# A change to a kernel

A Trainium2 kernel in raw Bass. Each change is traced through the code before it is run; then its result is given, and at the end why.

## The inputs

The reference program's inputs, by name, type and shape:

~~~text
x: float32 [64, 64, 128]
ctx_1024: float32 [64, 64, 128]
g_xattn: float32 [1]
g_ffn: float32 [1]
L0_ffn_shared_w1: float32 [512, 128]
L0_ffn_shared_w2: float32 [128, 512]
L0_ffn_experts_w1: float32 [8, 512, 128]
L0_ffn_experts_w2: float32 [8, 128, 512]
L0_ffn_gate_w: float32 [8, 128]
~~~

## The kernel

This version passes the check below. Parts that the changes do not touch are left out, as marked.

~~~python
import concourse.bass as bass
from concourse import mybir
from contextlib import ExitStack
def flamingo_gated_moe(nc, xP, ctxT, g_both, sw1T, sw2T, w1T, w2T, gateT, outP):
    f32 = mybir.dt.float32
    bf16 = mybir.dt.bfloat16
    i32 = mybir.dt.int32
    u32 = mybir.dt.uint32
    ALU = mybir.AluOpType
    ACT = mybir.ActivationFunctionType
    AX = mybir.AxisListType.X
    ds = bass.ds
    P = 128
    S = 64
    D = 128
    T = xP.shape[1]
    H = sw1T.shape[1]
    E = w1T.shape[1] // H
    STRIP = gateT.shape[1]
    K = 2
    TILES = T // P
    HC = H // P
    G = 4
    GROUPS = TILES // G
    GW = G * D
    GS = G * S
    EPS = 1e-5
# ... lines 28 to 34 left out
    SEGMENTS = KINDS * E
# ... lines 36 to 58 left out
    POWERS2 = 4
    LAST = GROUPS - 1
    LATE = LAST - 1
# ... lines 62 to 79 left out
    LOADS = ((0, 1), (1, 2), (2, 4), (4, 6), (6, 8))
    load_of = [next(i for i, (a, b) in enumerate(LOADS) if a <= g < b) for g in range(GROUPS)]
    stack = ExitStack()
    with stack:
# ... lines 84 to 87 left out
        x_dram = nc.dram_tensor("expert_rows", ((E + 1) * REGION, ROW), f32, kind="Internal").ap()
        y_dram = nc.dram_tensor("y_rows", (K * T + PADS * P, D), f32, kind="Internal").ap()
        y_by_token = [y_dram[k * T:(k + 1) * T, :].rearrange("(p c) d -> p (c d)", p=P) for k in range(K)]
        xres = sb("xres", [P, T])
        kT = sb("kT", [D, T])
        nT = sb("nT", [D, T])
        n = sb("n", [P, TILES, ROW])
        pad = sb("pad", [P, PADS, ROW])
        sw1 = sb("sw1", [D, H])
        sw2 = sb("sw2", [P, HC * D])
        w2 = sb("w2", [P, E * HC * D])
        w1_ring = sb("w1_ring", [D, W_RING, H])
        gT = sb("gT", [D, STRIP])
        strips = sb("strips", [P, P])
        ident = sb("ident", [P, P])
        mask = sb("mask", [P, S])
        ident_b = sb("ident_b", [P, P], bf16)
        ident_s = sb("ident_s", [P, G, S], bf16)
        before = sb("before", [P, P], bf16)
# ... lines 107 to 114 left out
        tanh_g = sb("tanh_g", [P, 2])
        stats = sb("stats", [P, 2, 2, G, 6])
        mv = sb("mv", [P, GROUPS + 3, 2, G, 2])
        var_eps = sb("var_eps", [P, GROUPS + 3, 2, G])
        rstd = sb("rstd", [P, GROUPS + 3, 2, G])
        shift = sb("shift", [P, GROUPS + 3, 2, G])
        neg_mean = sb("neg_mean", [P, GROUPS + 3, 2, G])
        half_bits = sb("half_bits", [P, 2, 2, G], i32)
        square = sb("square", [P, 2, 2, G])
        minus_half = sb("minus_half", [P, G])
# ... lines 125 to 128 left out
        sT = sb("sT", [P, 2, HC, GW])
        pick = sb("pick", [P, GROUPS, G, K, E])
# ... lines 131 to 135 left out
        slot = sb("slot", [P, TILES, K], i32)
        second_at = sb("second_at", [P, (GROUPS - GB) * G])
        offset_at = sb("offset_at", [P, (GROUPS - GB) * G, E])
        offset = sb("offset", [P, (GROUPS - GB) * G])
# ... lines 140 to 147 left out
        rows = sb("rows", [P, SEGMENTS])
# ... lines 149 to 166 left out
        gate = sb("gate", [P, USED])
        dest = sb("dest", [P, USED], i32)
        x_ring = sb("x_ring", [P, X_RING, ROW])
        xT = sb("xT", [D, X_SETS, SET * P])
        hT = sb("hT", [P, H_SLOTS, H])
# ... lines 172 to 177 stand in the diff
        ps_logit, ps_pos = bank[3][:, 3 * P:3 * P + G * STRIP], bank[3][:, G * E:(1 + PARTS) * G * E]
        ps_strips = bank[2][:, 0:P]
        ps_gc = bank[3][:, (1 + PARTS) * G * E:(1 + PARTS) * G * E + E]
        ps_early = bank[3][:, (1 + PARTS) * G * E + E:(1 + PARTS) * G * E + 2 * E]
        ps_so, ps_sup = [bank[4], bank[7]] * (LATE // 2) + [bank[0]], [bank[5], bank[6]]
        ps_last_sup, ps_last_so = [bank[1], bank[2], bank[5], bank[6]], [bank[1], bank[2]]
        ps_x = bank[0]
        shared = kT
        second_rows = [nT[:, g * GW:(g + 1) * GW] for g in range(LAST)] + [q[:, 0]]
# ... lines 187 to 191 left out
        x_in = [sem(f"x_in{i}") for i in range(len(LOADS))]
        ctx_in = [sem(f"ctx_in{i}") for i in range(len(LOADS))]
        sw_in = sem("sw_in")
        sw2_in = sem("sw2_in")
        w2_in = sem("w2_in")
        tanh_done = sem("tanh_done")
        s_psum = sem("s_psum")
        scores_done = sem("scores_done")
        scores_copied = sem("scores_copied")
        warm_ready = sem("warm_ready")
        stats1_part = sem("stats1_part")
        stats1_done = sem("stats1_done")
        shift1_done = sem("shift1_done")
        q_done = sem("q_done")
        attn_psum = sem("attn_psum")
        x1_done = sem("x1_done")
        stats2_part = sem("stats2_part")
        stats2_done = sem("stats2_done")
        rstd2_done = sem("rstd2_done")
        shift2_done = sem("shift2_done")
        pairs_done = sem("pairs_done")
        n_done = sem("n_done")
        nT_psum = sem("nT_psum")
        nT_done = sem("nT_done")
# ... lines 216 to 233 left out
        sup_psum = sem("sup_psum")
# ... lines 235 to 247 left out
        y_loaded = [[sem(f"y_loaded{k}_{g}") for g in range(GROUPS)] for k in range(K)]
        last_y_loaded = [sem(f"last_y_loaded{half}") for half in range(2)]
# ... lines 250 to 254 left out
        def at_least(eng, semaphore, value):
            if value > 0:
                eng.wait_ge(semaphore, value)
# ... lines 258 to 261 left out
        def ps_up(b):
            return bank[bank_of(b, UP_BANKS)]
        def ps_y(b):
            return bank[bank_of(b, Y_BANKS)][:, 0:D]
        def group(g):
            return slice(g * GW, (g + 1) * GW)
        def tile(g, t):
            return slice(g * GW + t * D, g * GW + (t + 1) * D)
        def half_cols(half):
# ... lines 271 to 278 stand in the diff
            return max((a for a in range(g) if ps_s[a] is ps_s[g]), default=None)
        def first(g):
            return g, 1
        def second(g):
            return g + 2, 0
        block = stack.enter_context(nc.Block())
        @block.sync
        def _(sp):
            def load_tokens(i):
                a, b = LOADS[i]
                sp.dma_start(xres[:, a * GW:b * GW], xP[:, a * GW:b * GW]).then_inc(x_in[i], 16)
# ... lines 290 to 295 left out
            sp.wait_ge(x_in[1], 16)
            load_tokens(2)
            sp.dma_start(sw1[:, :], sw1T).then_inc(sw_in, 16)
# ... lines 299 to 303 left out
            for half in range(2):
                cols = slice(half * E * H // 2, (half + 1) * E * H // 2)
                sp.dma_start(w2[:, cols], w2T[:, cols]).then_inc(w2_in, 16)
# ... lines 307 to 315 left out
            def load_w1(i):
# ... lines 317 to 322 left out
                at_least(sp, up_psum, last_with(first_of(i - W_RING)) + 1 if i >= W_RING else 0)
                sp.dma_start(w1_ring[:, slot_w], w1T[:, ds(at, H)]).then_inc(w1_in[slot_w], 16)
            def load_x(s):
                at_least(sp, xT_psum, s - X_SETS + 1)
                at_least(sp, gap_done, s - X_SETS + 1)
# ... lines 328 to 337 left out
            def store(g):
                sp.wait_ge(out_done, g + 1)
                sp.dma_start(outP[:, group(g)], xres[:, group(g)]).then_inc(stored, 16)
# ... lines 341 to 350 left out
            early_y = [(k, g) for g in range(GB) for k in range(K)] + [(0, g) for g in range(GB, GROUPS)]
# ... lines 352 to 380 left out
            sp.dma_start(second_rows[LAST][:, half_cols(0)], y_by_token[1][:, last_cols(0)]).then_inc(last_y_loaded[0], 16)
            for g in range(GC, LAST):
                load_y(1, g)
            for g in range(GC, LAST):
                store(g)
            sp.wait_ge(last_added, 2)
            sp.dma_start(outP[:, last_cols(1)], xres[:, last_cols(1)]).then_inc(stored, 16)
            sp.wait_ge(stored, 16 * (GROUPS + 1))
        @block.gpsimd
        def _(pool):
            step = [0]
            def chained(instruction):
                step[0] += 1
                instruction.then_inc(pool_steps, 1)
                pool.wait_ge(pool_steps, step[0])
            chained(pool.memset(minus_half[:, :], -0.5))
            chained(pool.memset(ident[:, :], 0.0))
            chained(pool.affine_select(out=ident[:, :], in_=ident[:, :], compare_op=ALU.not_equal, fill=1.0,
# ... lines 399 to 403 left out
            for half in range(P // S):
                chained(pool.affine_select(out=ident_s[:, :, :], in_=ident_s[:, :, :], compare_op=ALU.not_equal, fill=1.0,
                                           base=-half * S, pattern=[[0, G], [-1, S]], channel_multiplier=1))
            chained(pool.memset(mask[:, :], 1.0))
            chained(pool.affine_select(out=mask[:, :], in_=mask[:, :], compare_op=ALU.is_ge, fill=0.0,
                                       base=S, pattern=[[1, S]], channel_multiplier=-1))
# ... lines 410 to 425 stand in the diff
                                           base=0, pattern=[[1, P]], channel_multiplier=-1))
                chained(pool.memset(ones[:, :], 1.0))
                chained(pool.affine_select(out=not_before[:, :], in_=ones[:, :], compare_op=ALU.is_ge, fill=0.0,
                                           base=0, pattern=[[-1, P]], channel_multiplier=1))
                chained(pool.iota(n[:, :, ID], pattern=[[1, TILES]], base=0, channel_multiplier=TILES,
# ... lines 431 to 443 left out
                chained(pool.iota(pad[:, :, ID], pattern=[[P, PADS]], base=K * T, channel_multiplier=1,
                                  allow_small_or_imprecise_dtypes=True))
                pool.memset(unused[:, 0:1], 0.0).then_inc(consts_ready, 1)
            def scatter_x(g, t, k):
                i = g * G + t
# ... lines 449 to 458 stand in the diff
            norm2(1)
            for g in range(GROUPS):
                pool.wait_ge(slots_done, g + 1)
                for i, (t, k) in enumerate([(t, k) for t in range(G) for k in range(K if g < GB else 1)]):
                    scatter_x(g, t, k)
                    if (g, i) == (0, 1):
                        norm2(2)
                    elif (g, i) == (0, 6):
                        norm2(3)
            later = [(g, t) for g in range(GB, GROUPS) for t in range(G)]
# ... lines 469 to 474 left out
            for b in range(USED):
                scatter_y(b)
                if b == 0:
                    pool.wait_ge(slots_done, GROUPS + 1)
# ... lines 479 to 482 left out
        def _(act):
            act.dma_start(kT[:, 0:GW], ctxT[:, 0:GW]).then_inc(ctx_in[0], 16)
            act.dma_start(kT[:, GW:2 * GW], ctxT[:, GW:2 * GW]).then_inc(ctx_in[1], 16)
            act.dma_start(tanh_g[:, :], g_both).then_inc(g_in, 16)
            act.dma_start(gT[:, :], gateT).then_inc(gT_in, 16)
# ... lines 488 to 505 stand in the diff
                    act.activation(n[:, g * G + t, 0:D], xres[:, tile(g, t)], ACT.Identity,
                                   bias=shift[:, slot, kind, t:t + 1], scale=rstd[:, slot, kind, t:t + 1]).then_inc(n_done, 1)
# ... lines 508 to 515 stand in the diff
                at_least(act, logit_psum, g)
                act.activation(strips[:, :], ps_strips, ACT.Copy).then_inc(strips_done, 1)
            def shared_silu(i):
                g = i // HC
                act.wait_ge(sup_psum, i + 1)
                at_least(act, sdown_done, g - 1)
                act.activation(sT[:, g % 2, i % HC], ps_sup[i % 2][:, :], ACT.Silu).then_inc(sT_done, 1)
            def copy_shared(g):
                act.wait_ge(sdown_done, g + 1)
                act.activation(shared[:, group(g)], ps_so[g][:, :], ACT.Copy, scale=tanh_g[:, 1:2]).then_inc(shared_out, 1)
            def tanh_gates():
                act.wait_ge(g_in, 16)
                act.activation(tanh_g[:, :], tanh_g[:, :], ACT.Tanh).then_inc(tanh_done, 1)
                act.wait_ge(tanh_done, 1)
                act.activation(half_g[:, :], tanh_g[:, 1:2], ACT.Copy, scale=0.5).then_inc(tanh_done, 1)
                act.wait_ge(tanh_done, 2)
            centre_and_scale(0, 0)
            centre_and_scale(0, 1)
            tanh_gates()
            centre_and_scale(1, 0)
# ... lines 536 to 542 stand in the diff
            shared_silu(0)
            copy_scores(4)
            centre_and_scale(3, 0)
            copy_scores(5)
            shared_silu(1)
            shared_silu(2)
# ... lines 549 to 552 left out
            evacuate_nT(1)
# ... lines 554 to 562 left out
            evacuate_nT(2)
# ... lines 564 to 572 left out
            evacuate_nT(3)
# ... lines 574 to 584 left out
            evacuate_nT(4)
# ... lines 586 to 594 left out
            evacuate_nT(5)
# ... lines 596 to 601 left out
            evacuate_nT(6)
# ... lines 603 to 608 left out
            evacuate_nT(7)
# ... lines 610 to 616 left out
            def set_gates(s):
                act.wait_ge(gap_done, s + 1)
                cols = slice(sets[s][0], last_of(s))
                act.activation(tanh_gap[:, cols], gap[:, cols], ACT.Tanh, scale=0.5).then_inc(gate_done, 1)
                act.wait_ge(gate_done, 2 * s + 1)
                act.activation(gate[:, cols], tanh_gap[:, cols], ACT.Identity, bias=half_g[:, :], scale=half_g[:, :])\
                    .then_inc(gate_done, 1)
            def silu(b):
                act.wait_ge(up_psum, b + 1)
                at_least(act, y_psum, last_with(b - H_SLOTS) + 1 if b >= H_SLOTS else 0)
                act.activation(hT[:, b % H_SLOTS], ps_up(b)[:, :], ACT.Silu).then_inc(hT_done, 1)
            def evacuate_y(b):
                act.wait_ge(y_psum, b + 1)
                at_least(act, scattered[b % Y_RING], 16 * (b // Y_RING))
                act.wait_ge(gate_done, 2 * (set_of[b] + 1))
                act.activation(y[:, b % Y_RING], ps_y(b), ACT.Copy, scale=gate[:, b:b + 1]).then_inc(y_done, 1)
# ... lines 633 to 640 left out
            act.wait_ge(sdown_done, LAST - 1)
            for c in range(HC):
                act.wait_ge(sup_psum, HC * LAST + c + 1)
                act.activation(sT[:, LAST % 2, c], ps_last_sup[c][:, :], ACT.Silu).then_inc(sT_done, 1)
            for j in range(Y_RING):
                act.wait_ge(scattered[j], 16 * len(range(j, USED, Y_RING)))
            act.dma_start(second_rows[LAST][:, half_cols(1)], y_by_token[1][:, last_cols(1)]).then_inc(last_y_loaded[1], 16)
            act.wait_ge(last_added, 1)
            act.dma_start(outP[:, last_cols(0)], xres[:, last_cols(0)]).then_inc(stored, 16)
        @block.vector
        def _(dve):
            step = [0]
            def chained(instruction):
                step[0] += 1
                instruction.then_inc(route, 1)
                dve.wait_ge(route, step[0])
            def mean_variance(g, slot_kind, which, part_done):
                slot, kind = slot_kind
                for t in range(G):
                    dve.bn_stats(stats[:, which, g % 2, t, :], xres[:, tile(g, t)]).then_inc(part_done, 1)
                dve.wait_ge(part_done, G * (2 * g + 1))
# ... lines 662 to 671 stand in the diff
                if g < GROUPS // 2:
                    for_power(first(g)).then_inc(stats1_done, 1)
            def norms(slots, kinds):
                out, var = rstd[:, slots, kinds], var_eps[:, slots, kinds]
                bits, sq = half_bits[:, :, kinds], square[:, :, kinds]
                chained(dve.tensor_scalar(var, mv[:, slots, kinds, :, 1], EPS, None, ALU.add))
                chained(dve.tensor_scalar(bits, var.bitcast(i32), 1, None, ALU.logical_shift_right))
                chained(dve.tensor_scalar(out.bitcast(i32), bits, -1.0, float(0x5f3759df), ALU.mult, ALU.add))
                for _ in range(3):
                    chained(dve.tensor_tensor(sq, out, out, ALU.mult))
                    chained(dve.scalar_tensor_tensor(out=sq, in0=sq, scalar=-0.5, in1=var, op0=ALU.mult, op1=ALU.mult))
                    chained(dve.scalar_tensor_tensor(out=out, in0=sq, scalar=1.5, in1=out, op0=ALU.add, op1=ALU.mult))
                return dve.scalar_tensor_tensor(out=shift[:, slots, kinds], in0=mv[:, slots, kinds, :, 0], scalar=-1.0,
                                                in1=out, op0=ALU.mult, op1=ALU.mult)
            def mask_scores(g):
                if g == 0:
                    dve.wait_ge(consts_ready, 1)
                if g in COPIED:
                    dve.wait_ge(scores_copied, COPIED.index(g) + 1)
                else:
                    dve.wait_ge(s_psum, g + 1)
                from_ = masked(g) if g in COPIED else ps_s[g][:, 0:GS]
# ... lines 694 to 706 stand in the diff
            def add_shared(g):
                dve.wait_ge(shared_out, g + 1)
                dve.tensor_tensor(xres[:, group(g)], xres[:, group(g)], shared[:, group(g)], ALU.add).then_inc(shared_done, 1)
            def choose(g):
                tiles = slice(g * G, (g + 1) * G)
# ... lines 712 to 726 left out
                if g < GB:
                    chained(dve.tensor_tensor(to_add[:, 0:E, 1:].rearrange("p e t -> p t e"), pick[:, g, :, 0], pick[:, g, :, 1],
                                              ALU.add))
# ... lines 730 to 732 left out
                dve.tensor_tensor_scan(so_far[:, 0:apart].rearrange("p e t -> p (e t)"),
                                       restart[:, 0:apart].rearrange("p e t -> p (e t)"),
                                       to_add[:, 0:apart].rearrange("p e t -> p (e t)"), 0.0, ALU.mult, ALU.add)\
                    .then_inc(so_far_done, 1)
            def place(g):
                tiles = slice(g * G, (g + 1) * G)
# ... lines 739 to 745 left out
                if g < GB:
                    dve.tensor_tensor(placed[:, :, :, :], pick[:, g], at.unsqueeze(2).to_broadcast([P, G, K, E]), ALU.mult)\
                        .then_inc(pos_read, 1)
                else:
                    dve.tensor_tensor(placed[:, :, :, :].rearrange("p t k e -> p t (k e)"),
                                      pick[:, g].rearrange("p t k e -> p t (k e)"), at, ALU.mult).then_inc(pos_read, 1)
                dve.wait_ge(pos_read, g + 1)
                if g < GB:
                    dve.tensor_reduce(slot[:, tiles, :], placed[:, :, :, :], AX, ALU.max).then_inc(slots_done, 1)
                else:
                    dve.tensor_reduce(slot[:, tiles, 0], placed[:, :, 0, :], AX, ALU.max).then_inc(slots_done, 1)
# ... lines 757 to 761 left out
            def place_second():
                chained(dve.tensor_tensor(offset_at[:, :, :], pick[:, GB:, :, 1, :].rearrange("p g t e -> p (g t) e"),
                                          count[:, 0:E].unsqueeze(1).to_broadcast([P, (GROUPS - GB) * G, E]), ALU.mult))
                chained(dve.tensor_reduce(offset[:, :], offset_at[:, :, :], AX, ALU.add))
                dve.tensor_tensor(slot[:, GB * G:, 1], second_at[:, :], offset[:, :], ALU.add).then_inc(slots_done, 1)
            def whole_blocks(segments, shift):
                chained(dve.tensor_scalar(rows_i[:, segments], rows_i[:, segments], shift, shift, ALU.logical_shift_right,
                                          ALU.logical_shift_left))
                chained(dve.tensor_copy(rows[:, segments], rows_i[:, segments]))
            def look_up(lo, hi, segments, moved):
# ... lines 772 to 776 left out
                chained(dve.tensor_tensor(as_table(steps), as_table(passed),
                                          expert_step[:, 0:segments].unsqueeze(1).to_broadcast([P, used, segments]), ALU.mult))
                chained(dve.tensor_reduce(expert_of[:, lo:hi], as_table(steps), AX, ALU.add))
                chained(dve.tensor_tensor(as_table(gained), as_table(passed)[0:1],
                                          gain[0:1, 0:segments].unsqueeze(1).to_broadcast([1, used, segments]), ALU.mult))
                chained(dve.tensor_reduce(row_f[:, lo:hi], as_table(gained), AX, ALU.add))
                if moved is None:
                    chained(dve.tensor_tensor(row_at[:, lo:hi], row_f[:, lo:hi], block_start[0:1, lo:hi], ALU.add))
                else:
                    chained(dve.scalar_tensor_tensor(out=row_at[:, lo:hi], in0=row_f[:, lo:hi], scalar=moved,
                                                     in1=block_start[0:1, lo:hi], op0=ALU.add, op1=ALU.add))
                dve.tensor_scalar(weight_at[:, lo:hi], expert_of[0:1, lo:hi], float(E - 1), float(H), ALU.min, ALU.mult)\
                    .then_inc(tables_done, 1)
            def tables_early():
                dve.wait_ge(consts_ready, 3)
                chained(dve.tensor_copy(rows_i[:, 0:E], count_early[:, :]))
                whole_blocks(slice(0, E), P_SHIFT + 1)
                chained(dve.tensor_scalar(gain[:, 0:E], rows[:, 0:E], -1.0, float(REGION), ALU.mult, ALU.add))
                chained(dve.tensor_tensor_scan(upto[:, 0:E], ones_s[:, 0:E], rows[:, 0:E], 0.0, ALU.mult, ALU.add))
                look_up(0, EARLY, E, None)
            def early_rows():
                chained(dve.tensor_scalar(capped[:, 1:], upto[:, 0:E], float(EARLY * P), None, ALU.min))
                chained(dve.tensor_tensor(taken[:, :], capped[:, 1:], capped[:, 0:E], ALU.subtract))
                chained(dve.tensor_scalar(base[:, :], taken[:, 0:1], -float(EARLY * P), None, ALU.add))
                chained(dve.tensor_tensor(starts[:, 0:E], region_row[:, 0:E], taken[:, :], ALU.add))
            def tables_full():
                chained(dve.tensor_copy(rows_i[:, 0:E], count[:, 0:E]))
                whole_blocks(slice(0, E), P_SHIFT + 1)
                chained(dve.tensor_tensor(length[:, 0:E], rows[:, 0:E], taken[:, :], ALU.subtract))
                chained(dve.tensor_tensor(gain[:, 0:E - 1], starts[:, 1:E], starts[:, 0:E - 1], ALU.subtract))
                chained(dve.tensor_tensor(gain[:, 0:E - 1], gain[:, 0:E - 1], length[:, 0:E - 1], ALU.subtract))
                chained(dve.tensor_tensor_scan(upto[:, 0:E], ones_s[:, 0:E], length[:, 0:E], float(EARLY * P), ALU.mult, ALU.add))
                look_up(EARLY, FULL, E, base[0:1, :])
            def region_ends():
                first, total = slice(0, E), slice(2 * E, 3 * E)
                chained(dve.tensor_copy(until[:, first], count[:, 0:E]))
                chained(dve.tensor_tensor(until[:, E:2 * E], count[:, 0:E], count_gc[:, :], ALU.add))
                chained(dve.tensor_tensor(until[:, total], count[:, 0:E], count[:, E:], ALU.add))
                dve.tensor_tensor(end_row[:, :], until[0:1, total], region_row[0:1, 0:E], ALU.add).then_inc(end_row_done, 1)
            def tables_rest():
                chained(dve.tensor_scalar(rows_i[:, E:], until[:, :], float(P - 1), None, ALU.add))
                whole_blocks(slice(E, SEGMENTS), P_SHIFT)
                chained(dve.tensor_tensor(length[:, E:], rows[:, E:], rows[:, 0:SEGMENTS - E], ALU.subtract))
                chained(dve.tensor_tensor(starts[:, E:SEGMENTS], region_row[:, :], rows[:, 0:SEGMENTS - E], ALU.add))
                chained(dve.tensor_tensor(gain[:, :], starts[:, 1:], starts[:, 0:SEGMENTS], ALU.subtract))
                chained(dve.tensor_tensor(gain[:, :], gain[:, :], length[:, :], ALU.subtract))
                chained(dve.tensor_tensor_scan(upto[:, :], ones_s[:, :], length[:, :], float(EARLY * P), ALU.mult, ALU.add))
# ... lines 824 to 828 left out
            dve.memset(ones_s[:, :], 1.0)
            dve.memset(starts[:, SEGMENTS:], float(E * REGION))
            dve.memset(capped[:, 0:1], 0.0)
            dve.memset(expert_step[:, :], 1.0)
            chained(dve.memset(pad[:, :, :], 0.0))
# ... lines 834 to 846 stand in the diff
            mask_scores(3)
            statistics2(1)
            statistics1(4)
            choose(0)
            residual(2)
            place(0)
            statistics2(2)
            mask_scores(4)
            statistics1(5)
            mask_scores(5)
            norms(slice(4, 6), slice(1, 2)).then_inc(pairs_done, 1)
            mask_scores(6)
            residual(3)
            mask_scores(7)
            statistics2(3)
            statistics1(6)
            residual(4)
            choose(1)
            place(1)
            residual(5)
            statistics2(4)
            statistics2(5)
            statistics1(7)
            norms(slice(6, 8), slice(0, 2)).then_inc(pairs_done, 1)
            choose(2)
            place(2)
            residual(6)
            statistics2(6)
            choose(3)
            residual(7)
            place(3)
            statistics2(7)
            choose(4)
            norms(slice(8, 10), slice(0, 1)).then_inc(pairs_done, 1)
# ... lines 881 to 886 left out
            def copy_xT(s):
                blocks = len(sets[s])
                dve.wait_ge(xT_psum, s + 1)
                at_least(dve, up_psum, last_of(s - X_SETS) if s >= X_SETS else 0)
                dve.tensor_copy(xT[:, s % X_SETS, 0:blocks * P], ps_x[:, 0:blocks * P]).then_inc(xT_done, 1)
            def gate_gaps(s):
                blocks = len(sets[s])
                cols = slice(sets[s][0], last_of(s))
                ring = slice(s % X_SETS * SET, s % X_SETS * SET + blocks)
                chained(dve.tensor_tensor(is_second[:, cols], x_ring[:, ring, AT + 1].bitcast(u32), expert_of[:, cols], ALU.is_equal))
                chained(dve.tensor_tensor(margin[:, cols], x_ring[:, ring, TOP], x_ring[:, ring, TOP + 1], ALU.subtract))
                chained(dve.scalar_tensor_tensor(out=dest[:, cols], in0=is_second[:, cols], scalar=float(T),
                                                 in1=x_ring[:, ring, ID], op0=ALU.mult, op1=ALU.add))
                chained(dve.tensor_scalar(side[:, cols], is_second[:, cols], -2.0, 1.0, ALU.mult, ALU.add))
                dve.tensor_tensor(gap[:, cols], side[:, cols], margin[:, cols], ALU.mult).then_inc(gap_done, 1)
            def add_first(g):
                dve.wait_ge(y_loaded[0][g], 16)
                dve.tensor_tensor(xres[:, group(g)], xres[:, group(g)], kT[:, group(g)], ALU.add).then_inc(half_done, 1)
            def add_second(g):
                dve.wait_ge(half_done, g + 1)
                dve.wait_ge(y_loaded[1][g], 16)
                dve.tensor_tensor(xres[:, group(g)], xres[:, group(g)], second_rows[g], ALU.add).then_inc(out_done, 1)
            choose(LAST)
            copy_xT(0)
            place(LAST)
# ... lines 912 to 931 left out
            def add_last_half(half):
                cols = last_cols(half)
                dve.wait_ge(last_y_loaded[half], 16)
                dve.wait_ge(half_done, GROUPS + half)
                dve.tensor_tensor(xres[:, cols], xres[:, cols], second_rows[LAST][:, half_cols(half)], ALU.add)\
                    .then_inc(half_done, 1)
            def add_last_shared(half):
                cols = last_cols(half)
                dve.wait_ge(half_done, GROUPS + 1 + half)
                dve.wait_ge(sdown_done, GROUPS + half)
                dve.scalar_tensor_tensor(out=xres[:, cols], in0=ps_last_so[half][:, half_cols(half)], scalar=tanh_g[:, 1:2],
                                         in1=xres[:, cols], op0=ALU.mult, op1=ALU.add).then_inc(last_added, 1)
            def add_late():
                dve.wait_ge(half_done, LATE + 1)
                dve.wait_ge(y_loaded[1][LATE], 16)
                dve.tensor_tensor(xres[:, group(LATE)], xres[:, group(LATE)], second_rows[LATE], ALU.add)\
                    .then_inc(late_summed, 1)
            def add_late_shared():
                dve.wait_ge(late_summed, 1)
                dve.wait_ge(sdown_done, LATE + 1)
                dve.scalar_tensor_tensor(out=xres[:, group(LATE)], in0=ps_so[LATE][:, :], scalar=tanh_g[:, 1:2],
                                         in1=xres[:, group(LATE)], op0=ALU.mult, op1=ALU.add).then_inc(out_done, 1)
            for g in range(GB, GROUPS):
# ... lines 955 to 964 left out
        def _(pe):
            def score(g):
                pe.wait_ge(ctx_in[load_of[g]], 16)
# ... lines 968 to 971 left out
                elif scored_in_bank_of(g) is not None:
                    pe.wait_ge(scores_done, scored_in_bank_of(g) + 1)
                pe.matmul(ps_s[g][:, 0:GS], ident_b[:, :], ident_s[:, :, :].rearrange("p t d -> p (t d)"), start=True, stop=False,
                          skip_group_check=True)
                for t in range(G):
                    for half in range(P // S):
                        at = g * GW + t * P + half * S
                        k_s = kT[:, at:at + S]
                        last = pe.matmul(ps_s[g][half * S:(half + 1) * S, t * S:(t + 1) * S], k_s, k_s, start=False,
                                         stop=(t == G - 1), skip_group_check=True)
# ... lines 982 to 1006 stand in the diff
            def logits(g):
                pe.wait_ge(strips_done, g + 1)
                at_least(pe, pos_read, g)
                pe.transpose(ps_logit, strips[:, :], ident[:, :]).then_inc(logit_psum, 1)
            def positions(g):
# ... lines 1012 to 1019 left out
                last = pe.matmul(out, ones[:, :], share, start=False, stop=True)
                if g == GB - 1:
                    last = pe.matmul(ps_early, ones[:, :], so_far[:, 0:E, G], start=True, stop=True)
                if g == GC - 1:
                    last = pe.matmul(ps_gc, ones[:, :], so_far[:, E:, G], start=True, stop=True)
                last.then_inc(pos_psum, 1)
            def counts():
                pe.wait_ge(pos_read, GROUPS)
# ... lines 1028 to 1041 stand in the diff
                if (g, t) == (0, 0):
                    pe.wait_ge(sw2_in, 16)
                    pe.wait_ge(scores_done, 2)
                if (g, t) == (1, 0):
                    pe.wait_ge(scores_done, 8)
                at_least(pe, shared_out, g - 1)
                for c in range(HC):
                    last = pe.matmul(ps_so[g][:, cols], sT[:, g % 2, c, cols], sw2[:, c * D:(c + 1) * D],
                                     start=(c == 0), stop=(c == HC - 1))
                if t == G - 1:
                    last.then_inc(sdown_done, 1)
            def keep_warm(times):
                for _ in range(times):
                    pe.matmul(ps_warm[:, :], warm[:, 0:P], warm[:, :], start=True, stop=True)
            pe.wait_ge(warm_ready, 1)
            keep_warm(8)
            score(0)
            score(1)
# ... lines 1060 to 1072 stand in the diff
            shared_up(2)
            positions(0)
            score(6)
            shared_up(3)
            score(7)
            shared_down(0, 0)
# ... lines 1079 to 1083 left out
            shared_up(4)
            logits(1)
            shared_up(5)
            shared_down(0, 3)
            transpose_n(2)
            shared_up(6)
            apply_scores(4)
            shared_up(7)
# ... lines 1092 to 1095 left out
            shared_up(8)
            shared_up(9)
            shared_down(1, 1)
            logits(2)
            shared_up(10)
            shared_down(1, 2)
            transpose_n(3)
            shared_up(11)
# ... lines 1104 to 1106 left out
            shared_up(12)
            shared_up(13)
            apply_scores(6)
            positions(2)
            shared_up(14)
# ... lines 1112 to 1117 left out
            shared_up(15)
            logit_strips(4)
            positions(3)
            shared_up(16)
            shared_down(3, 0)
            shared_up(17)
            logits(4)
            shared_up(18)
# ... lines 1126 to 1128 left out
            shared_up(19)
# ... lines 1130 to 1132 left out
            shared_up(20)
            shared_up(21)
# ... lines 1135 to 1138 left out
            shared_up(22)
            shared_up(23)
# ... lines 1141 to 1143 left out
            shared_up(24)
            logits(6)
            shared_down(4, 3)
            shared_up(25)
# ... lines 1148 to 1150 left out
            def transpose_rows(s):
                if s == 0:
                    pe.wait_ge(scores_done, GROUPS)
                at_least(pe, xT_done, s)
                for i, b in enumerate(sets[s]):
# ... lines 1156 to 1158 left out
                    last = pe.transpose(ps_x[:, i * P:(i + 1) * P], x_ring[:, j, 0:D], ident[:, :])
                last.then_inc(xT_psum, 1)
            weight_reg = [pe.alloc_register(f"pe_weight{i}") for i in range(4)]
            def set_weights(b):
                pe.reg_load(weight_reg[b % 4], weight_at[0:1, b:b + 1])
            def up(b):
                s = set_of[b]
                w = weights_of(b)
                pe.wait_ge(xT_done, s + 1)
                pe.wait_ge(w1_in[w % W_RING], 16 * (w // W_RING + 1))
# ... lines 1169 to 1177 stand in the diff
                width = 2 * P if b < FULL else P
                for j in range(H // width):
                    c = (b % 2) * (HC // 2) + j if b < FULL else j
                    last = pe.matmul(ps_up(b)[:, j * width:(j + 1) * width],
                                     w1_ring[:, w % W_RING, c * P:(c + 1) * P],
                                     xT[:, s % X_SETS, i * P:i * P + width], start=True, stop=True)
                last.then_inc(up_psum, 1)
            def hidden(b, c):
                if b < FULL:
                    at = (c % (HC // 2)) * 2 * P + (b % 2) * P
                    return hT[:, (b - b % 2 + c // (HC // 2)) % H_SLOTS, at:at + P]
                return hT[:, b % H_SLOTS, c * P:(c + 1) * P]
            def down(b):
# ... lines 1191 to 1194 left out
                elif bank_of(b, Y_BANKS) == 3:
# ... lines 1196 to 1198 left out
                for c in range(HC):
                    last = pe.matmul(ps_y(b), hidden(b, c), w2[:, ds(at + c * D, D)],
                                     start=(c == 0), stop=(c == HC - 1))
                last.then_inc(y_psum, 1)
            positions(6)
            logit_strips(7)
            shared_up(26)
# ... lines 1206 to 1209 left out
            shared_up(27)
# ... lines 1211 to 1232 left out
            for c in range(HC):
                pe.matmul(ps_last_sup[c][:, :], sw1[:, c * P:(c + 1) * P], nT[:, group(LAST)], start=True, stop=True)\
                    .then_inc(sup_psum, 1)
# ... lines 1236 to 1238 left out
            for t in range(G):
                half = t // (G // 2)
                cols = slice(t * P, (t + 1) * P)
                for c in range(HC):
                    if t == 0:
                        pe.wait_ge(sT_done, HC * LAST + c + 1)
                    last = pe.matmul(ps_last_so[half][:, cols], sT[:, LAST % 2, c, cols], sw2[:, c * D:(c + 1) * D],
                                     start=(c == 0), stop=(c == HC - 1))
                if t % (G // 2) == G // 2 - 1:
                    last.then_inc(sdown_done, 1)
def kernel(**inputs):
# ... lines 1250 to 1252 left out
    P = 128
    x = np.asarray(inputs["x"])
    B, S, D = x.shape
    T = B * S
    w1, w2 = np.asarray(inputs["L0_ffn_experts_w1"]), np.asarray(inputs["L0_ffn_experts_w2"])
    sw1, sw2 = np.asarray(inputs["L0_ffn_shared_w1"]), np.asarray(inputs["L0_ffn_shared_w2"])
    E, H, _ = w1.shape
    laid_out = {
        "xP": x.reshape(T // P, P, D).transpose(1, 0, 2).reshape(P, T),
        "ctxT": np.asarray(inputs["ctx_1024"]).reshape(T, D).T,
        "g_both": np.broadcast_to(np.stack([np.asarray(inputs["g_xattn"])[0], np.asarray(inputs["g_ffn"])[0]]), (P, 2)),
        "sw1T": sw1.T,
        "sw2T": sw2.reshape(D, H // P, P).transpose(2, 1, 0).reshape(P, H),
        "w1T": w1.transpose(2, 0, 1).reshape(D, E * H),
        "w2T": w2.reshape(E, D, H // P, P).transpose(3, 0, 2, 1).reshape(P, E * H),
# ... lines 1268 to 1279 left out
~~~

## The check

Each version is built for the chip and then run in the instruction-level simulator with its race detector on. The run must end, and the outputs must be finite and agree with the reference within bounds. A version can fail by a data race, a semaphore race, a deadlock, NaN or inf, wrong values, a read of memory that it has not written, or a refusal by the build. The simulator fills memory that was never written with NaN and refuses most reads of bytes that still belong to an earlier tile. The race detector takes semaphore waits and drains, with what follows from them, as order. Queue order serves between TensorE's matmuls and transposes, except in the row-tile case below; on another engine it does not order a compute instruction's write after an earlier compute instruction's read, whatever the distance. It also counts as data races, when nothing orders them, two engines on one PSUM bank and 32-partition quadrant, reads included; two matmuls from different row tiles of one tiling mode into one bank and quadrant; and two Pool instructions in which different Q7 cores both read or both write the same 16 partitions, the cores being counted from each operand's start partition. A wait on an engine's compute instruction covers its earlier compute instructions. Most reads of SBUF or PSUM bytes last written under another tensor's name are refused, padding included.

## Change 1, to the kernel above

~~~diff
--- before.py
+++ after.py
@@ -172,6 +172,7 @@
         y = sb("y", [P, Y_RING, D])
         bank = [stack.enter_context(nc.psum_tensor(f"bank{i}", [P, 512], f32)) for i in range(8)]
         ps_q, ps_n = bank[1], bank[2]
+        ps_first_q, ps_first_n = [bank[1], bank[6]], [bank[2], bank[3]]
         ps_s = [bank[0], bank[4], bank[7], bank[5], bank[0], bank[7], bank[0], bank[7]]
         COPIED = (4, 5)
         ps_warm = bank[3]
@@ -271,8 +272,12 @@
             return slice(half * GW // 2, (half + 1) * GW // 2)
         def last_cols(half):
             return slice(LAST * GW + half * GW // 2, LAST * GW + (half + 1) * GW // 2)
-        def in_range(g):
-            return 0 <= g < GROUPS
+        def steps_to(g):
+            return g + 2
+        def tiles_of(half):
+            return range(half * G // 2, (half + 1) * G // 2)
+        def norms_of(half):
+            return slice(half * G // 2, (half + 1) * G // 2)
         def masked(g):
             return scores[:, g] if g < 2 else hT[:, g - 2, 0:GS]
         def scored_in_bank_of(g):
@@ -410,16 +415,23 @@
             chained(pool.affine_select(out=mask[0:S, :], in_=mask[0:S, :], compare_op=ALU.is_ge, fill=0.0,
                                        base=0, pattern=[[1, S]], channel_multiplier=-1))
             pool.memset(unused[:, 0:1], 0.0).then_inc(consts_ready, 1)
-            def norm(slot_kind, done):
+            def norm(slot_kind, some, done):
                 slot, kind = slot_kind
-                chained(pool.tensor_tensor(rstd[:, slot, kind], var_eps[:, slot, kind], minus_half[:, :], ALU.pow))
-                pool.tensor_tensor(shift[:, slot, kind], neg_mean[:, slot, kind], rstd[:, slot, kind], ALU.mult).then_inc(done, 1)
+                chained(pool.tensor_tensor(rstd[:, slot, kind, some], var_eps[:, slot, kind, some], minus_half[:, some], ALU.pow))
+                pool.tensor_tensor(shift[:, slot, kind, some], neg_mean[:, slot, kind, some], rstd[:, slot, kind, some],
+                                   ALU.mult).then_inc(done, 1)
+            def norm1_half(half):
+                pool.wait_ge(stats1_done, half + 1)
+                norm(first(0), norms_of(half), shift1_done)
+            def norm2_half(half):
+                pool.wait_ge(stats2_done, half + 1)
+                norm(second(0), norms_of(half), shift2_done)
             def norm1(g):
-                pool.wait_ge(stats1_done, g + 1)
-                norm(first(g), shift1_done)
+                pool.wait_ge(stats1_done, steps_to(g))
+                norm(first(g), slice(0, G), shift1_done)
             def norm2(g):
-                pool.wait_ge(stats2_done, g + 1)
-                norm(second(g), shift2_done)
+                pool.wait_ge(stats2_done, steps_to(g))
+                norm(second(g), slice(0, G), shift2_done)
             def routing_constants():
                 chained(pool.memset(before[:, :], 1.0))
                 chained(pool.affine_select(out=before[:, :], in_=before[:, :], compare_op=ALU.is_gt, fill=0.0,
@@ -449,10 +461,12 @@
                 pool.indirect_dma_start(out=x_dram[:, :],
                                         out_offset=bass.IndirectOffsetOnAxis(ap=slot[:, i, k:k + 1], axis=0),
                                         in_=n[:, i, :], in_offset=None).then_inc(x_scattered[stage_of(g, k)], 16)
-            norm1(0)
+            norm1_half(0)
+            norm1_half(1)
             norm1(1)
+            norm2_half(0)
+            norm2_half(1)
             routing_constants()
-            norm2(0)
             norm1(2)
             norm1(3)
             block_constants()
@@ -488,18 +502,23 @@
             act.preload_act_table(ACT.Silu)
             def centre_and_scale(g, half):
                 slot, kind = first(g)
-                if g < GROUPS // 2:
-                    act.wait_ge(shift1_done, g + 1)
+                if g == 0:
+                    act.wait_ge(shift1_done, half + 1)
+                elif g < GROUPS // 2:
+                    act.wait_ge(shift1_done, steps_to(g))
                 else:
                     act.wait_ge(pairs_done, g // 2 - 1)
-                at_least(act, attn_psum, g - 1)
+                if g > 1:
+                    act.wait_ge(attn_psum, steps_to(g - 2))
                 for t in range(half * G // 2, (half + 1) * G // 2):
                     act.activation(q[:, g % 2, t * D:(t + 1) * D], xres[:, tile(g, t)], ACT.Identity,
                                    bias=shift[:, slot, kind, t:t + 1], scale=rstd[:, slot, kind, t:t + 1]).then_inc(q_done, 1)
             def normalise(g, half):
                 slot, kind = second(g)
-                if g < POWERS2:
-                    act.wait_ge(shift2_done, g + 1)
+                if g == 0:
+                    act.wait_ge(shift2_done, half + 1)
+                elif g < POWERS2:
+                    act.wait_ge(shift2_done, steps_to(g))
                 else:
                     act.wait_ge(pairs_done, g // 2)
                 for t in range(half * G // 2, (half + 1) * G // 2):
@@ -508,8 +527,11 @@
             def copy_scores(g):
                 act.wait_ge(s_psum, g + 1)
                 act.activation(masked(g), ps_s[g][:, 0:GS], ACT.Copy).then_inc(scores_copied, 1)
+            def evacuate_first_nT(half):
+                act.wait_ge(nT_psum, half + 1)
+                act.activation(nT[:, half_cols(half)], ps_first_n[half][:, half_cols(half)], ACT.Copy).then_inc(nT_done, 1)
             def evacuate_nT(g):
-                act.wait_ge(nT_psum, g + 1)
+                act.wait_ge(nT_psum, steps_to(g))
                 act.activation(nT[:, group(g)], ps_n[:, :], ACT.Copy).then_inc(nT_done, 1)
             def evacuate_strips(g):
                 act.wait_ge(strips_psum, g + 1)
@@ -536,7 +558,8 @@
             centre_and_scale(1, 1)
             normalise(0, 0)
             normalise(0, 1)
-            evacuate_nT(0)
+            evacuate_first_nT(0)
+            evacuate_first_nT(1)
             centre_and_scale(2, 0)
             evacuate_strips(0)
             centre_and_scale(2, 1)
@@ -662,10 +685,31 @@
                 for t in range(G):
                     dve.bn_aggr(mv[:, slot, kind, t, :], stats[:, which, g % 2, t, :]).then_inc(part_done, 1)
                 dve.wait_ge(part_done, G * (2 * g + 2))
-            def for_power(slot_kind):
+            def half_mean_variance(half, slot_kind, which, part_done):
                 slot, kind = slot_kind
-                dve.tensor_scalar(neg_mean[:, slot, kind], mv[:, slot, kind, :, 0], -1.0, None, ALU.mult)
-                return dve.tensor_scalar(var_eps[:, slot, kind], mv[:, slot, kind, :, 1], EPS, None, ALU.add)
+                for t in tiles_of(half):
+                    dve.bn_stats(stats[:, which, 0, t, :], xres[:, tile(0, t)]).then_inc(part_done, 1)
+                dve.wait_ge(part_done, G * half + G // 2)
+                for t in tiles_of(half):
+                    dve.bn_aggr(mv[:, slot, kind, t, :], stats[:, which, 0, t, :]).then_inc(part_done, 1)
+                dve.wait_ge(part_done, G * (half + 1))
+            def for_power(slot_kind, some=slice(0, G)):
+                slot, kind = slot_kind
+                dve.tensor_scalar(neg_mean[:, slot, kind, some], mv[:, slot, kind, some, 0], -1.0, None, ALU.mult)
+                return dve.tensor_scalar(var_eps[:, slot, kind, some], mv[:, slot, kind, some, 1], EPS, None, ALU.add)
+            def half_statistics1(half):
+                dve.wait_ge(x_in[load_of[0]], 16)
+                half_mean_variance(half, first(0), 0, stats1_part)
+                for_power(first(0), norms_of(half)).then_inc(stats1_done, 1)
+            def half_residual(half):
+                dve.wait_ge(tanh_done, 1)
+                dve.wait_ge(attn_psum, half + 1)
+                dve.scalar_tensor_tensor(out=xres[:, half_cols(half)], in0=ps_first_q[half][:, half_cols(half)], scalar=tanh_g[:, 0:1],
+                                         in1=xres[:, half_cols(half)], op0=ALU.mult, op1=ALU.add).then_inc(x1_done, 1)
+            def half_statistics2(half):
+                dve.wait_ge(x1_done, half + 1)
+                half_mean_variance(half, second(0), 1, stats2_part)
+                for_power(second(0), norms_of(half)).then_inc(stats2_done, 1)
             def statistics1(g):
                 dve.wait_ge(x_in[load_of[g]], 16)
                 mean_variance(g, first(g), 0, stats1_part)
@@ -694,13 +738,11 @@
                 dve.tensor_tensor(masked(g).rearrange("p (t d) -> p t d", d=S), from_.rearrange("p (t d) -> p t d", d=S),
                                   mask[:, :].unsqueeze(1).to_broadcast([P, G, S]), ALU.mult).then_inc(scores_done, 1)
             def residual(g):
-                if g == 0:
-                    dve.wait_ge(tanh_done, 1)
-                dve.wait_ge(attn_psum, g + 1)
+                dve.wait_ge(attn_psum, steps_to(g))
                 dve.scalar_tensor_tensor(out=xres[:, group(g)], in0=ps_q[:, :], scalar=tanh_g[:, 0:1],
                                          in1=xres[:, group(g)], op0=ALU.mult, op1=ALU.add).then_inc(x1_done, 1)
             def statistics2(g):
-                dve.wait_ge(x1_done, g + 1)
+                dve.wait_ge(x1_done, steps_to(g))
                 mean_variance(g, second(g), 1, stats2_part)
                 if g < POWERS2:
                     for_power(second(g)).then_inc(stats2_done, 1)
@@ -834,13 +876,16 @@
             dve.memset(expert_step[:, :].rearrange("p (i e) -> p i e", e=E)[:, :, E - 1], float(1 - E))
             chained(dve.memset(pad[:, :, AT:AT + RANKED], -1.0))
             dve.memset(expert_step[:, SEGMENTS - 1:], 0.0).then_inc(cleared, 1)
-            statistics1(0)
+            half_statistics1(0)
+            half_statistics1(1)
+            mask_scores(0)
             statistics1(1)
-            mask_scores(0)
+            half_residual(0)
+            half_statistics2(0)
+            half_residual(1)
+            half_statistics2(1)
             mask_scores(1)
             mask_scores(2)
-            residual(0)
-            statistics2(0)
             statistics1(2)
             statistics1(3)
             residual(1)
@@ -982,25 +1027,32 @@
                 last.then_inc(s_psum, 1)
             def apply_scores(g):
                 pe.wait_ge(scores_done, g + 1)
-                at_least(pe, x1_done, g)
+                if g > 0:
+                    pe.wait_ge(x1_done, steps_to(g - 1))
                 for t in range(G):
+                    out = ps_first_q[t // (G // 2)] if g == 0 else ps_q
                     pe.wait_ge(q_done, G * g + t + 1)
                     cols = slice(t * P, (t + 1) * P)
                     for half in range(P // S):
                         rows = slice(half * S, (half + 1) * S)
-                        last = pe.matmul(ps_q[rows, cols], masked(g)[rows, t * S:(t + 1) * S], q[rows, g % 2, cols],
+                        last = pe.matmul(out[rows, cols], masked(g)[rows, t * S:(t + 1) * S], q[rows, g % 2, cols],
                                          start=True, stop=True)
+                    if g == 0 and t == G // 2 - 1:
+                        last.then_inc(attn_psum, 1)
                 last.then_inc(attn_psum, 1)
             def transpose_n(g):
                 at_least(pe, strips_done, g)
                 for t in range(G):
+                    out = ps_first_n[t // (G // 2)] if g == 0 else ps_n
                     pe.wait_ge(n_done, G * g + t + 1)
-                    last = pe.transpose(ps_n[:, t * P:(t + 1) * P], n[:, g * G + t, 0:D], ident[:, :])
+                    last = pe.transpose(out[:, t * P:(t + 1) * P], n[:, g * G + t, 0:D], ident[:, :])
+                    if g == 0 and t == G // 2 - 1:
+                        last.then_inc(nT_psum, 1)
                 last.then_inc(nT_psum, 1)
             def logit_strips(g):
                 if g == 0:
                     pe.wait_ge(gT_in, 16)
-                pe.wait_ge(nT_done, g + 1)
+                pe.wait_ge(nT_done, steps_to(g))
                 for t in range(G):
                     last = pe.matmul(ps_strips[t * STRIP:(t + 1) * STRIP, :], gT[:, :], nT[:, tile(g, t)], start=True, stop=True)
                 last.then_inc(strips_psum, 1)
@@ -1028,14 +1080,22 @@
                 pe.matmul(ps_pos[:, 0:PARTS * E], ones[:, :], so_far[:, :, G], start=True, stop=True)\
                     .then_inc(count_psum, 1)
             def shared_up(i):
-                if i == 0:
-                    pe.wait_ge(sw_in, 16)
-                    pe.wait_ge(scores_done, 4)
-                pe.wait_ge(nT_done, i // HC + 1)
+                pe.wait_ge(nT_done, steps_to(i // HC))
                 at_least(pe, sT_done, i - 1)
                 c = i % HC
                 pe.matmul(ps_sup[i % 2][:, :], sw1[:, c * P:(c + 1) * P], nT[:, group(i // HC)],
                           start=True, stop=True).then_inc(sup_psum, 1)
+            def shared_up_half(i, half):
+                if (i, half) == (0, 0):
+                    pe.wait_ge(sw_in, 16)
+                    pe.wait_ge(scores_done, 4)
+                if (i, half) == (1, 0):
+                    pe.wait_ge(x1_done, 2)
+                pe.wait_ge(nT_done, half + 1)
+                last = pe.matmul(ps_sup[i][:, half_cols(half)], sw1[:, i * P:(i + 1) * P], nT[:, half_cols(half)],
+                                 start=True, stop=True)
+                if half == 1:
+                    last.then_inc(sup_psum, 1)
             def shared_down(g, t):
                 cols = slice(t * P, (t + 1) * P)
                 pe.wait_ge(sT_done, HC * (g + 1))
@@ -1060,13 +1120,15 @@
             score(2)
             apply_scores(0)
             score(3)
+            keep_warm(2)
             apply_scores(1)
-            keep_warm(5)
             transpose_n(0)
+            shared_up_half(0, 0)
+            shared_up_half(0, 1)
             logit_strips(0)
-            shared_up(0)
+            shared_up_half(1, 0)
+            shared_up_half(1, 1)
             logits(0)
-            shared_up(1)
             score(4)
             apply_scores(2)
             score(5)
@@ -1169,9 +1231,9 @@
                 if earlier(b, UP_BANKS) >= 0:
                     pe.wait_ge(hT_done, earlier(b, UP_BANKS) + 1)
                 elif bank_of(b, UP_BANKS) == 1:
-                    pe.wait_ge(x1_done, GROUPS)
+                    pe.wait_ge(x1_done, steps_to(LAST))
                 elif bank_of(b, UP_BANKS) == 2:
-                    pe.wait_ge(nT_done, GROUPS)
+                    pe.wait_ge(nT_done, steps_to(LAST))
                 else:
                     pe.wait_ge(sT_done, HC * LAST)
                 i = first_of(w) - sets[s][0]
~~~

### Trace

1. The hunks in order.
- New `ps_first_q` (banks 1, 6) and `ps_first_n` (banks 2, 3).
- `in_range` removed; `steps_to`, `tiles_of`, `norms_of` added.
- Pool: `norm` takes a slice; `norm1_half`, `norm2_half` added; thresholds become g+2; group 0's norm2 moves before `routing_constants`.
- ACT: thresholds of `centre_and_scale`, `normalise`, `evacuate_nT`; new `evacuate_first_nT`.
- DVE: half statistics, half residual, new issue order.
- PE: `apply_scores` and `transpose_n` split for g = 0; `logit_strips` and `shared_up` thresholds; `shared_up_half`; `keep_warm(2)` replaces `keep_warm(5)`, earlier; `up` thresholds.

2. Counts per semaphore. `apply_scores(0)` increments `attn_psum` at t = 1 and again after t = 3, on different matmuls: 2. Each later g adds one, so group g ends at g+2 = `steps_to(g)`. `x1_done`: two half residuals, then one each; group 7 gives 9, and `up` waits `steps_to(LAST)` = 9. `nT_psum` is 2 then +1, and `evacuate_nT(1)` waits 3. `nT_done` is 2 then +1, final 9. `stats1_done`: 2, then 3, 4, 5 for g = 1..3, matching `norm1(g)`; `shift1_done` follows alike. `stats2_done` and `shift2_done` also run 1..5. All meet their waits, and each of these has printed increments from one engine only.

3. Part counts. `half_mean_variance(0)`: two `bn_stats` reach 2, wait `G * half + G // 2` = 2; two `bn_aggr` reach 4, wait 4. Half 1: 6 and 8. `statistics1(1)` then waits 12 and 16, from 8+4 and 12+4. The same holds for `stats2_part`: group 0 ends at 8, group 1 at 16. Group 2 rewrites `stats[:, 0, 0]` only after DVE has waited for 8, so the earlier reads are ordered. `half_residual` overwriting what `bn_stats` read is ordered by the same waits.

4. Pool halves. For half 1, `some` = 2:4 and all of `rstd`, `var_eps`, `minus_half` are [P, 2]. `var_eps` is the last DVE instruction and carries the increment, so a wait on it covers `neg_mean`. The pow is `chained`, so the multiply reads finished `rstd`. Every operand starts at partition 0, so each Q7 core stays on its own 16 partitions.

5. Are `xres` writes safe against ACT? `half_residual(0)` waits `attn_psum` 1, whose matmul followed `q_done` 2, so ACT has read tiles 0 and 1. Half 1 waits 2, after `q_done` 4. `tanh_done` 1 is waited for in both; the later `residual(g)` drops it, but DVE has passed it already. `normalise(0, half)` waits `shift2_done` half+1, which descends from `stats2_done` and `x1_done`, so it reads the updated half.

6. Bank 1 and bank 6 in attention. DVE reads bank 1 columns 0:256 while PE writes t = 2, 3 to bank 6: different banks. DVE then reads bank 6 while PE may run `score(3)` (bank 5) and `keep_warm(2)` (bank 3). `apply_scores(1)` writes bank 1 only after `x1_done >= 2`. Inside one t the two row tiles write partitions 0:64 and 64:128, different quadrants, so the bank rule is met in bank 6 as in bank 1.

7. Can `shared_up(1)` collide in bank 6 with the DVE read there? `shared_up_half(1, 0)` has `pe.wait_ge(x1_done, 2)`, the completion of `half_residual(1)`. Closed. Bank 5 of `shared_up_half(0, 0)` held score 3, whose reader `mask_scores(3)` is covered by `scores_done` 4.

8. Bank 3 as a transpose target. The earlier writers are `keep_warm` on PE, which queue order covers. ACT reads columns 256:512 after `nT_psum >= 2`. PE's next bank 3 write is `logits(0)` at column 384; before it `logit_strips(0)` has waited `nT_done >= 2`, hence ACT's read is over. Meanwhile PE writes banks 5, 2 and 6. Moving `keep_warm` ahead of `transpose_n(0)` matters: none now lands between the transposes and their evacuation.

9. Bank 2. While ACT evacuates half 0, PE transposes t = 2, 3 into bank 3. `logit_strips(0)` writes bank 2 after `nT_done >= 2`. `transpose_n(1)` still waits `strips_done` 1. Closed.

10. Halves of one `ps_sup` bank both use `start=True`. The Trainium skill's PSUM page says `first_mm` clears bits of the bank, not data, so columns 0:256 survive the second half's matmul; nothing accumulates across them. `sup_psum` is incremented only for half 1, giving 1 and 2, and shared indices 2 onward continue correctly. PE matmuls complete in program order, so the one increment covers both halves. `nT` columns 0:256 are written before `nT_done` 1, the rest before 2.

11. Reordered waits: is there a cycle?
DVE: `half_statistics1` twice, `mask_scores(0)` (needs `score(0)` and `consts_ready` 1, signalled before Pool's norms), `statistics1(1)`, half residuals, half statistics, `mask_scores(1)`, `mask_scores(2)`, `statistics1(2)`, `statistics1(3)`, `residual(1)`, `mask_scores(3)`.
PE: `apply_scores(0)` needs mask 0 and `q_done` 4; q needs `shift1_done` 2, early in Pool. `apply_scores(1)` needs mask 1, which needs `attn_psum` 2, `x1_done` 2 and the tanh, among waits met earlier. `transpose_n(0)` needs `n_done`, hence Pool's `norm2_half`, which follows `norm1(1)`, fed by `statistics1(1)`. `shared_up_half(0, 0)` needs mask 3, behind `residual(1)`, which needs `apply_scores(1)`, already issued.
ACT: `centre_and_scale(1, *)` needs `shift1_done` 3 and precedes `normalise(0, *)`; `evacuate_first_nT` needs the transposes; `centre_and_scale(2, 0)` needs `shift1_done` 4, from `statistics1(2)`, which waits for nothing later than mask 2. `evacuate_strips(0)` follows and needs `logit_strips(0)`, whose predecessors are all satisfied. No cycle.

12. Does Pool's late `routing_constants` starve anything? The printed chain up to `norm2_half(1)` uses only `ident_b`, `ident_s`, `mask`, `ident` and `minus_half`, built earlier. The iota writes the ID column of `n`, while `normalise` writes columns 0:D. No conflict shows.

13. WAR on `q[:, 0]`: `centre_and_scale(2, *)` waits `attn_psum` `steps_to(0)` = 2, meaning all of `apply_scores(0)`; g = 3 waits 3. Closed.

14. Left-out lines could still use `in_range` or an old count; the printed lines show no such use, and nothing is decided on them.

15. No printed fault remains. The riskiest new access is ACT's read of bank 3 beside the later `ps_logit` write, closed by `pe.wait_ge(nT_done, steps_to(g))` in `logit_strips(0)`; next is bank 6, closed by `pe.wait_ge(x1_done, 2)`. The forecast is a pass.

Verdict before the run: it passes the check (chance of passing: 87 in 100).

### Result

The version passed the check.

## Why change 1 passed

A near version failed with a data race:

~~~text
PsumBankConflict: PSUM bank conflict (core 0): DVE READ(bank1) and the earlier PE WRITE(bank1) both use PSUM bank 1, partitions 0-31, and nothing orders them: the earlier instruction is PE instruction #42 and engine DVE is only synchronized with PE instructions through #39.
Prior Instruction I-3547 :  PE Matmult wait:S[q_done]>=4 out=[dt.float32@bank1_set+384:[[512, 64], [1, 128]]] in=[dt.float32@q_set+384:[[1024, 64], [1, 128]], dt.float32@scores_set+192:[[512, 64], [1, 64]]] start_tensor_calc=True stop_tensor_calc=True tile_size=(64, 64) tile_position=(0, 0) 
[cut]
~~~

From that version to this one (the hunks that bear on the fault; 2 others are left out):

~~~diff
--- before.py
+++ after.py
@@ -173,4 +173,5 @@
         bank = [stack.enter_context(nc.psum_tensor(f"bank{i}", [P, 512], f32)) for i in range(8)]
         ps_q, ps_n = bank[1], bank[2]
+        ps_first_q, ps_first_n = [bank[1], bank[6]], [bank[2], bank[3]]
         ps_s = [bank[0], bank[4], bank[7], bank[5], bank[0], bank[7], bank[0], bank[7]]
         COPIED = (4, 5)
@@ -704,5 +705,5 @@
                 dve.wait_ge(tanh_done, 1)
                 dve.wait_ge(attn_psum, half + 1)
-                dve.scalar_tensor_tensor(out=xres[:, half_cols(half)], in0=ps_q[:, half_cols(half)], scalar=tanh_g[:, 0:1],
+                dve.scalar_tensor_tensor(out=xres[:, half_cols(half)], in0=ps_first_q[half][:, half_cols(half)], scalar=tanh_g[:, 0:1],
                                          in1=xres[:, half_cols(half)], op0=ALU.mult, op1=ALU.add).then_inc(x1_done, 1)
             def half_statistics2(half):
@@ -1030,9 +1031,10 @@
                     pe.wait_ge(x1_done, steps_to(g - 1))
                 for t in range(G):
+                    out = ps_first_q[t // (G // 2)] if g == 0 else ps_q
                     pe.wait_ge(q_done, G * g + t + 1)
                     cols = slice(t * P, (t + 1) * P)
                     for half in range(P // S):
                         rows = slice(half * S, (half + 1) * S)
-                        last = pe.matmul(ps_q[rows, cols], masked(g)[rows, t * S:(t + 1) * S], q[rows, g % 2, cols],
+                        last = pe.matmul(out[rows, cols], masked(g)[rows, t * S:(t + 1) * S], q[rows, g % 2, cols],
                                          start=True, stop=True)
                     if g == 0 and t == G // 2 - 1:
@@ -1087,4 +1090,6 @@
                     pe.wait_ge(sw_in, 16)
                     pe.wait_ge(scores_done, 4)
+                if (i, half) == (1, 0):
+                    pe.wait_ge(x1_done, 2)
                 pe.wait_ge(nT_done, half + 1)
                 last = pe.matmul(ps_sup[i][:, half_cols(half)], sw1[:, i * P:(i + 1) * P], nT[:, half_cols(half)],
~~~

Splitting group 0's attention lets DVE start `half_residual(0)` at `attn_psum` 1, while PE still issues the matmuls for t = 2 and 3. The place most easily broken is therefore the PSUM bank that both touch. Here `ps_first_q = [bank[1], bank[6]]` with `out = ps_first_q[t // (G // 2)] if g == 0 else ps_q` sends t = 2 and 3 to bank 6, so DVE's read of bank 1 meets no PE write.

The near version kept both halves in `ps_q`, bank 1. Its message names a PE matmul into `bank1_set+384` after `q_done` 4, which is t = 3 of group 0, against a DVE read of bank 1, likely `half_residual(0)`: DVE was synchronized only through PE #39, and the write was #42. Disjoint columns do not help. The deciding rule is the check's, and the Trainium skill's PSUM page states it too: two engines must not be in one bank and 32-partition quadrant at once, whatever the address.

Bank 6 is next used by `shared_up_half(1, 0)`, which PE issues only after it has waited for `x1_done` 2 (already in `apply_scores(1)`, and again in the added `pe.wait_ge(x1_done, 2)`), so after `half_residual(1)` has read it. The transposes get the same split, into banks 2 and 3; the message shown, which is cut, says nothing of a conflict there.

On a chip. No chip run of this version is shown, and a pass in the simulator leaves that open.

The trace in hindsight. The forecast was right. Steps 6 and 7 decided it: the second half goes to bank 6, and `x1_done` 2 guards its reuse. Steps 8 and 9 close the matching split of the transposes.

Recounted: `attn_psum`, `x1_done` and `nT_done` each end at 9; the part counts run 2, 4, 6, 8, then 12 and 16.

One statement is false: step 8 says that moving `keep_warm` ahead of `transpose_n(0)` matters, but the removed `keep_warm(5)` already stood ahead of it. The change moves the warm-up ahead of `apply_scores(1)`, and in neither place does it land between the transposes and their evacuation. The rest of step 8 holds. Steps 11 and 12 rest partly on left-out lines: parts of the PE and ACT sequences and of the Pool constants are not printed. The pass settles, for the simulator, the doubt of step 14 about left-out uses of `in_range` or old counts, and the question of a cycle in step 11.

To carry over. When a PSUM result is signalled in halves so that another engine starts early, check that the half still being written lies in a different bank, or a different 32-partition quadrant, from the half being read, and that the borrowed bank's next writer waits for that reader.
